# A change to a kernel

A Trainium2 kernel in Tile. Each change is traced through the code before it is run; then its result is given, and at the end why.

## The kernel

This version passes the check below. Parts that the changes do not touch are left out, as marked.

~~~python
from contextlib import ExitStack
import concourse.bass as bass
import concourse.tile as tile
from concourse import mybir
from concourse.masks import make_identity
from concourse._compat import with_exitstack
FP = mybir.dt.float32
FR = mybir.dt.float32r
AF = mybir.ActivationFunctionType
ALU = mybir.AluOpType
AX = mybir.AxisListType
PSUM = bass.MemoryType.PSUM
DRAM = bass.MemoryType.DRAM
P = 128
D = 512
NC = 4
T = 64
LK = 1601
LP = 1602
NKV = 8
G = 4
NT = 13
TAIL = LK - 12 * P
BLK = [(0, 384), (384, 384), (768, 384), (1152, 450)]
LB = 3
DIN = 1024
NCH = 8
NST = 16
HO = 1360
H8 = 170
NDN = 11
ISC = 128.0 ** -0.5
LAST_STAGE = 6
PINNED = ("vector", "scalar", "gpsimd")
WOB = 3
KVB, OB, MB = 4, 1, 1
VB, SB = 16, 11
VPLAN = ((), (0,), (1, 2), (3,), (4, 5), (6,), (7,), (8,), (9, 10), (11,), (12,), ())
KPLAN = (1, 2, None, 3, None, 0)
CPLAN = (0, 1, 2, None, None, 3)
AVPLAN = ((), (), (0, 1, 2, 3), (4, 5, 6, 7), (8, 9, 10, 11), (12,))
EXPLAN = ((0,), (1, 2), (3,), (4, 5), (6,), ())
BUFS = {"a2": 5, "lv": 3, "bc": 1, "xpad": 1, "b2": 5, "b4": 2, "w2": 3, "xr": 2}
BUFS_TAIL = {"a2": 6, "du": 2, "bc": 2, "xpad": 4, "s4": 11, "kb": 3, "b2": 8, "b4": 3, "w2": 12, "xr": 2}
def rows_of(t):
    return TAIL if t == 12 else P
class Late:
    def __init__(self, kernel, eng):
        self.kernel, self.tc, self.eng = kernel, kernel.tc, eng
    def __getattr__(self, name):
        f = getattr(self.eng, name)
        if not self.kernel.pinning:
            return f
        return lambda *a, **k: self.tc.keep_in_program_order(f(*a, **k))
class Side:
    def __init__(self, kernel, engines):
        self.nc = kernel.tc.nc
        self.late = {e: Late(kernel, getattr(self.nc, e)) for e in engines}
    def __getattr__(self, name):
        return self.late.get(name) or getattr(self.nc, name)
class Kernel:
    def __init__(self, ctx, tc, ins, out):
        self.ctx, self.tc, self.nc = ctx, tc, tc.nc
        self.i = ins
        self.out = out
        self.B = ins["x"].shape[0] // T
        self.n = 0
        self.pinning = True
        self.flush = False
    def nm(self, s):
        self.n += 1
        return f"{s}_{self.n}"
    def sb(self, tag, shape, dt=FP, bufs=None, pool=None):
        if pool is None:
            pool, bufs = self.ca if tag in MAMBA_TAGS else self.cp, bufs or self.bufs.get(tag)
            if tag in REST and self.tp and not self.tail:
                pool, bufs, tag = self.tp, REST[tag], tag + "_r"
        return pool.tile(shape, dt, name=self.nm(tag), tag=tag, bufs=bufs)
    def split(self, hi, lo, src, bias=None, eng=None):
        nc = self.nc
        eng = eng or nc.vector
        if bias is None:
            nc.scalar.copy(hi, src)
            eng.tensor_tensor(lo, src, hi.bitcast(FP), ALU.subtract)
        else:
            nc.scalar.activation(hi, src, AF.Identity, bias=bias)
            eng.scalar_tensor_tensor(lo, src, bias, hi.bitcast(FP), ALU.add, ALU.subtract)
    def rsqrt(self, out, v, eps, scale, pool, shape, big=None):
        nc = self.nc
        big = shape[1] > 1 if big is None else big
        w = self.sb("a2" if big else "rsq_w", shape, pool=None if big else pool)
        t = self.sb("a2" if big else "rsq_t", shape, pool=None if big else pool)
        eps = eps[: shape[0]]
        nc.scalar.activation(w, v, AF.Ln, bias=eps, scale=scale)
        nc.scalar.activation(w, w, AF.Exp, scale=-0.5)
        if big:
            nc.vector.tensor_scalar(t, v, scale, eps, ALU.mult, ALU.add)
            nc.vector.tensor_tensor(t, t, w, ALU.mult)
        else:
            nc.vector.scalar_tensor_tensor(t, v, eps, w, ALU.add, ALU.mult)
        nc.vector.scalar_tensor_tensor(t, t, -0.5, w, ALU.mult, ALU.mult)
        nc.vector.scalar_tensor_tensor(out, t, 1.5, w, ALU.add, ALU.mult)
    def recip(self, out, w):
        nc = self.nc
        nc.scalar.activation(out, w, AF.Ln)
        nc.scalar.activation(out, out, AF.Exp, scale=-1.0)
        nc.vector.tensor_tensor(w, w, out, ALU.mult)
        nc.vector.scalar_tensor_tensor(out, w, 2.0, out, ALU.subtract, ALU.mult, reverse0=True)
    def layernorm(self, out, x, n, pool):
        nc = self.nc
        st = self.sb("ln_st", [P, 6], pool=pool)
        mv = self.sb("ln_mv", [P, 2], pool=pool)
        rs = self.sb("ln_rs", [P, 1], pool=pool)
        nc.vector.bn_stats(st[:n], x)
        nc.vector.bn_aggr(mv[:n], st[:n])
        self.rsqrt(rs[:n], mv[:n, 1:2], self.eps5, 1.0, pool, [n, 1])
        nc.vector.tensor_scalar(out, x, mv[:n, 0:1], rs[:n], ALU.subtract, ALU.mult)
    def consts(self):
        nc, i = self.nc, self.i
        c = self.ctx.enter_context(self.tc.tile_pool(name="const", bufs=1))
        self.c = c
        self.ident = c.tile([P, P], FP, name="ident")
        make_identity(nc, self.ident)
        self.eps5 = c.tile([P, 1], FP, name="eps5")
        nc.gpsimd.memset(self.eps5, 1e-5)
        self.ones = c.tile([P, P], FP, name="ones")
        nc.gpsimd.memset(self.ones, 1.0)
        self.eps6 = c.tile([P, 1], FP, name="eps6")
        nc.gpsimd.memset(self.eps6, 1e-6)
        def ld(name, shape):
            t = c.tile(shape, FP, name="c_" + name)
            nc.sync.dma_start(out=t, in_=i[name])
            return t
        self.bq = ld("bq", [P, 32])
        self.bk = ld("bk", [P, NKV])
        self.bv = ld("bv", [P, NKV])
    def consts2(self):
        nc, i = self.nc, self.i
        c = self.c
        def ld(name, shape):
            t = c.tile(shape, FP, name="c_" + name)
            nc.sync.dma_start(out=t, in_=i[name])
            return t
        self.cw = ld("conv_w", [P, NCH, 4])
        self.cb = ld("conv_b", [P, NCH])
        self.bdt = ld("b_dt", [P, NCH])
        self.A = ld("A_log", [P, NCH, NST])
        self.Dp = ld("Dp", [P, NCH])
# ... lines 149 to 157 left out
    def scratch(self):
        d = self.ctx.enter_context(self.tc.tile_pool(name="scr", bufs=1, space=DRAM))
        self.d = d
        def t(name, shape):
            return d.tile(shape, FP, name="d_" + name)
        B = self.B
# ... lines 164 to 172 left out
        self.dn_s = [t(f"dn{c}", [P, D]) for c in range(NDN)]
        self.bc_s = [t(f"bc{g}", [32, P]) for g in range(B // 2)]
    def q_ln(self, p):
        nc, i = self.nc, self.i
        self.qp = p
        NQ = self.B * T
        self.qT = p.tile([P, 2, NC, NQ], FR, name="q_lnT", bufs=1)
# ... lines 180 to 203 left out
    def q_split(self, src, w, h=None):
        nc, p = self.nc, self.qp
        t = self.sb("q_w", [P, NC, w], pool=p, bufs=2)
        nc.sync.dma_start(out=t, in_=src)
        h = h or self.sb("q_wh", [P, 2, NC, w], FR, pool=p, bufs=2)
        self.split(h[:, 0], h[:, 1], t)
        return h
    def q_head(self, kv):
        nc, i, p = self.nc, self.i, self.qp
        NQ = self.B * T
        first = kv == 0
        wk = self.sb("wk", [P, 2, NC, P], FR, pool=self.xp, bufs=1) if first else None
        wk = self.q_split(i["Wk"][kv], P, wk)
# ... lines 217 to 245 left out
                wv = self.sb("wv", [P, 2, NC, 256], FR, pool=self.xp, bufs=1) if first else None
# ... lines 247 to 250 left out
    def x_ctx(self, b, k):
        nc = self.nc
        o, w = BLK[k]
        if k == LB:
            t = self.sb("cxt", [P, 2, NC, BLK[LB][1]], FR, pool=self.xp, bufs=1)
        else:
            t = self.sb("cxb", [P, 2, NC, BLK[0][1]], FR, pool=self.xp, bufs=3)
        for c in range(NC):
            st = self.sb("cst", [P, BLK[LB][1]], pool=self.xp, bufs=3)
            nc.sync.dma_start(out=st[:, :w], in_=self.i["ctxT"][b, c, :, o : o + w])
            self.split(t[:, 0, c, :], t[:, 1, c, :], st[:, :w], eng=nc.gpsimd)
        self.ctxb[(b, k)] = t
    def cblk(self, b, k):
        if (b, k) not in self.ctxb:
            self.x_ctx(b, k)
        return self.ctxb[(b, k)]
    def at(self, t):
        blk = min(t // 3, LB)
        return blk, (t - 3 * blk) * P
    def x_v(self, b, j, t):
        nc = self.nc
        if j not in self.wv_t:
            w = self.sb("wv", [P, 2, NC, 256], FR, pool=self.xp, bufs=1)
# ... lines 274 to 276 left out
        ps = self.px.tile([P, D], FP, name=self.nm("v_ps"), tag="kv", bufs=KVB)[:, :256]
# ... lines 278 to 288 left out
    def x_w(self, b, i):
        if (b, i) == (0, 0):
            self.wkt[(b, i)] = self.kpre[0]
            return
        w = self.sb("wk", [P, 2, NC, P], FR, pool=self.xp, bufs=1)
        self.nc.sync.dma_start(out=w.bitcast(FP), in_=self.wk_s[i])
        self.wkt[(b, i)] = w
    def x_q(self, b, i):
        q = self.sb("q", [P, 2, 256], FR, pool=self.xp, bufs=2)
        self.nc.sync.dma_start(out=q.bitcast(FP), in_=self.q_s[i][b].rearrange("p l g t -> p l (g t)"))
        self.q[(b, i)] = q
    def x_k(self, b, i, blk, w):
# ... lines 301 to 303 left out
        ps = self.px.tile([P, D], FP, name=self.nm("k_ps"), tag="kv", bufs=KVB)
# ... lines 305 to 312 left out
    def x_s(self, b, i, st):
        nc = self.nc
        q = self.q[(b, i)]
        S = self.S.setdefault((b, i), [])
# ... lines 317 to 319 left out
        for g in [(2 * st, 2 * st + 1)] + ([(12,)] if st == 5 else []):
            sp = self.px.tile([P, 2, 256], FP, name=self.nm("s_ps"), tag="kv", bufs=KVB)
# ... lines 322 to 338 left out
    def x_max(self, b, i):
        nc = self.nc
        m = self.mf.pop((b, i))
        ps = self.px.tile([P, 2, 256], FP, name=self.nm("m_ps"), tag="m", bufs=MB)
        for h in range(2):
            nc.tensor.transpose(ps[:, 0, h * P : (h + 1) * P], m[:, 0, h * P : (h + 1) * P], self.ident)
        col = self.sb("mc", [P, 2], pool=self.xp, bufs=2)
        nc.vector.tensor_reduce(col, ps[:, 0].rearrange("p (h k) -> p h k", k=P), AX.X, ALU.max, negate=True)
        self.mm[(b, i)] = (ps, col)
    def x_spread(self, b, i):
        ps, col = self.mm[(b, i)]
        for h in range(2):
            self.nc.tensor.matmul(
                ps[:, 1, h * P : (h + 1) * P], lhsT=col[:, h : h + 1].to_broadcast([P, P]), rhs=self.ident, start=True, stop=True
            )
    def x_exp(self, b, i, n):
        nc = self.nc
        ps = self.mm[(b, i)][0]
        S = self.S[(b, i)]
# ... lines 358 to 388 left out
    def x_av(self, b, i, ts):
        nc = self.nc
        if ts[0] == 0:
            self.o[(b, i)] = self.px.tile([P, 2, 256], FP, name=self.nm("o_ps"), tag="o", bufs=OB)
        ps = self.o[(b, i)]
        j, hc = i // 2, (i % 2) * P
        S = self.S[(b, i)]
        for t in ts:
            r = rows_of(t)
            nc.tensor.matmul(ps[:, 0], lhsT=self.v[(b, j, t)][:r, hc : hc + P], rhs=S[t // 2][:r, t % 2], start=t == 0, stop=t == NT - 1)
# ... lines 399 to 415 left out
            ot = self.sb("ot", [P, 1, G, 2, T], pool=self.xp, bufs=OTB)
            nc.scalar.activation(ot[:, 0, :, odd], oav, AF.Identity, bias=self.bv[:, i : i + 1])
        else:
            ot = self.sb("ot", [P, 2, G, 2, T], FR, pool=self.xp, bufs=OTB)
# ... lines 420 to 425 left out
    def x_wo(self, b, i):
        nc = self.nc
        if i == 0:
            x = self.xw.tile([P, D], FP, name=self.nm("x1"), tag="x1")
# ... lines 430 to 435 left out
        ot = self.ot.pop((b, i))
        ps = self.px.tile([P, D], FP, name=self.nm("w_ps"), tag="kv", bufs=KVB)
# ... lines 438 to 463 left out
        def k(u, blk):
            if u and (*u, blk) not in self.kt:
                self.kt[(*u, blk)] = self.x_k(*u, blk, self.wkt[u])
                return 2.13
            return 0
# ... lines 469 to 522 left out
    def total(self, src, tag):
        nc = self.nc
        n = src.shape[1]
        ps = self.acc()
        nc.tensor.matmul(ps[:, :n], lhsT=self.ones, rhs=src, start=True, stop=True)
        t = self.sb(tag, [P, n])
        nc.vector.tensor_copy(t, ps[:, :n])
        return t
    def prep(self):
        nc, i = self.nc, self.i
        self.consts2()
        def hilo(src, dst):
            w = self.sb("b2", [P, D])
            nc.sync.dma_start(out=w, in_=src)
            t = self.sb("b4", [P, 2, D], FR)
            self.split(t[:, 0], t[:, 1], w, eng=nc.gpsimd)
            nc.sync.dma_start(out=dst, in_=t.bitcast(FP))
# ... lines 540 to 544 left out
        for c in range(NC):
            w = self.sb("b2", [P, D])
            nc.sync.dma_start(out=w, in_=i["ffnT"][c])
            pos = self.sb("b2", [P, D])
            nc.vector.tensor_scalar(pos, w, 0.5, None, ALU.is_gt)
            nt = self.sb("b2", [P, D])
            nc.vector.scalar_tensor_tensor(nt, w, -0.5, pos, ALU.is_lt, ALU.subtract)
            t = self.sb("b4", [P, 2, D], FR)
            nc.scalar.activation(t[:, 0], nt, AF.Copy, scale=-1.0)
            nc.sync.dma_start(out=self.ffn_s[c], in_=t[:, 0].bitcast(FP))
            m = self.sb("b2", [P, D])
            nc.vector.tensor_tensor(m, t[:, 0].bitcast(FP), w, ALU.mult)
            nc.vector.tensor_reduce(acc[:, 0, c : c + 1], m, AX.X, ALU.add)
# ... lines 558 to 562 left out
        self.s_ffn = self.c.tile([P, 1], FP, name="s_ffn")
# ... lines 564 to 576 left out
        for m, name in enumerate(("w_gate", "w_up", "w_down")):
            for hf in range(2):
                w = self.sb("b2", [P, D])
                nc.sync.dma_start(out=w[:, :340], in_=i[name][:, hf * 340 : (hf + 1) * 340])
                r = self.sb("po_r", [P, 2])
# ... lines 582 to 586 left out
        self.oct = self.c.tile([P, 3], FP, name="s_oct")
        self.othr = self.c.tile([P, 2, 3], FP, name="s_othr")
# ... lines 589 to 593 left out
        def tern(m, src, sgn, dst, w, ko):
            wt = self.sb("b2", [P, D])
            nc.sync.dma_start(out=wt[:, :w], in_=src)
            pos = self.sb("b2", [P, D])
            nc.vector.tensor_scalar(pos[:, :w], wt[:, :w], self.othr[:, 0, m : m + 1], None, ALU.is_gt)
            nc.vector.scalar_tensor_tensor(pos[:, :w], wt[:, :w], self.othr[:, 1, m : m + 1], pos[:, :w], ALU.is_lt, ALU.subtract)
            t = self.sb("b2", [P, D], FR)
            o = ko[1]
            nk = w // o
# ... lines 603 to 618 left out
        for k in range(NKV):
            for g in range(G):
                hilo(i["Wo"][k * G + g], self.wo_s[k][:, g])
                yield 1.5
    def lnT(self, x, n, hl=True, tg="b2"):
        ln = self.sb(tg, [P, D])
        self.layernorm(ln, x, P, self.cp)
        return self.trT(ln, n, hl, tg)
    def trT(self, ln, n, hl=True, tg="b2"):
        nc = self.nc
        tp = self.acc().rearrange("p (c t) -> p c t", t=P)
        for c in range(NC):
            nc.tensor.transpose(tp[:, c, :], ln[:, c * P : (c + 1) * P], self.ident)
        if hl:
            r = self.sb("b4", [P, 2, NC, P], FR)
            self.split(r[:, 0], r[:, 1], tp)
            return lambda c, a: r[:, a, c, :]
        r = self.sb(tg, [P, NC, P], FP)
        nc.scalar.copy(r, tp)
        return lambda c, a: r[:, c, :]
    def acc(self):
        return self.pc.tile([P, D], FP, name=self.nm("acc"), tag="acc", bufs=self.accb)
    def silu(self, x, e, r):
        nc = self.nc
        nc.scalar.activation(e, x, AF.Exp, scale=-1.0)
        nc.vector.tensor_scalar(e, e, 1.0, 1e38, ALU.add, ALU.min)
        self.recip(r, e)
        nc.vector.tensor_tensor(x, x, r, ALU.mult)
    def lin(self, lt, wts, N=D, exact=False, tg="w2"):
        ps = self.acc()[:, :N]
        for c, w in enumerate(wts):
            self.mm3(ps, lambda a: lt(c, a), w, N, c == 0, c == len(wts) - 1, exact, tg)
        return ps
    def mm32(self, ps, x, wt, start, stop):
        w = self.sb("w2", [P, D])
        self.nc.sync.dma_start(out=w, in_=wt)
        self.nc.tensor.matmul(ps, lhsT=x, rhs=w, start=start, stop=stop)
    def mm3(self, ps, lhsT, wt, N, start, stop, exact=False, tg="w2"):
        nc = self.nc
        if exact:
# ... lines 659 to 672 left out
    def chain(self, gi, bs):
# ... lines 674 to 677 left out
        def ffn(x, xo):
            fb = self.sb("b2", [P, D])
            nc.sync.dma_start(out=fb, in_=i["ffn_b"])
            nc.gpsimd.tensor_tensor(fb, fb, x, ALU.add)
            ps = self.lin(self.lnT(x, n), self.ffn_s, exact=True)
            yield 6
            nc.vector.scalar_tensor_tensor(xo, ps, self.s_ffn, fb, ALU.mult, ALU.add)
            yield 3
# ... lines 686 to 688 left out
            lambda x, xo: self.xattn1(bs, x, xo),
            self.attn1,
            self.ffn1,
        ]
        for f in blocks[: LAST_STAGE - 1]:
            xo = self.sb("xr", [P, D])
            yield from f(x, xo)
            x = xo
        nc.sync.dma_start(out=self.out[r0 : r0 + n, :], in_=x)
    def mamba(self, gi, x, xo):
        nc, i = self.nc, self.i
        tail = self.tail
        lt = self.lnT(x, P, hl=False, tg="a2")
        u = self.sb(self.tv, [P, NCH, 2, T])
        gs = 2 if tail else 4
        def proj(m):
            w = self.sb(self.tw, [P, NC, P])
            nc.sync.dma_start(out=w, in_=i["W_inT"][m])
            ps = self.acc()
            for k in range(NC):
                nc.tensor.matmul(ps[:, :P], lhsT=w[:, k, :], rhs=lt(k, 0), start=k == 0, stop=k == NC - 1)
            return ps[:, :P].rearrange("p (b t) -> p b t", t=T)
        def gate(c, z):
            nc.scalar.copy(z[:, c % 4], proj(NCH + c))
            if c % gs == gs - 1:
                self.silu(z[:, c % 4 - gs + 1 : c % 4 + 1], self.sb("a2", [P, gs, 2, T]), self.sb("a2", [P, gs, 2, T]))
        for c in range(NCH):
            psv = proj(c)
            xp = self.sb("xpad", [P, 2, T + 3])
            nc.gpsimd.memset(xp[:, :, 0:3], 0.0)
            nc.scalar.copy(xp[:, :, 3:], psv)
            uc = u[:, c]
            nc.scalar.activation(uc, xp[:, :, 0:T], AF.Identity, bias=self.cb[:, c : c + 1], scale=self.cw[:, c, 0:1])
            if not tail:
                yield 1
            for t in range(1, 4):
                nc.vector.scalar_tensor_tensor(uc, xp[:, :, t : t + T], self.cw[:, c, t : t + 1], uc, ALU.mult, ALU.add)
            yield 2 if tail else 1
            if c % gs == gs - 1:
                self.silu(u[:, c - gs + 1 : c + 1], self.sb("a2", [P, gs, 2, T]), self.sb("a2", [P, gs, 2, T]))
                yield gs
        wx = self.sb(self.tw, [P, NCH, 64])
        nc.sync.dma_start(out=wx, in_=i["W_xT"])
        ps = self.acc()
        for c in range(NCH):
            nc.tensor.matmul(ps[:64, :P], lhsT=wx[:, c, :], rhs=u[:, c].rearrange("p b t -> p (b t)"), start=c == 0, stop=c == NCH - 1)
        sm = self.sb("sm", [64, P], bufs=1)
        nc.scalar.copy(sm, ps[:64, :P])
        sq = self.sb("a2", [64, P])
        nc.vector.tensor_tensor(sq, sm, sm, ALU.mult)
        ps2 = self.acc()
        nc.tensor.matmul(ps2[:64, :P], lhsT=self.rblk, rhs=sq, start=True, stop=True)
        rs = self.sb("a2", [64, P])
        self.rsqrt(rs, ps2[:64, :P], self.eps6, self.rmean, self.cp, [64, P])
        nc.vector.tensor_tensor(sm, sm, rs, ALU.mult)
        nc.sync.dma_start(out=self.bc_s[gi], in_=sm[32:64])
        yield 3
        if tail:
            z = self.sb(self.tv, [P, NCH, 2, T])
            for c in range(NCH):
                gate(c, z[:, c // 4 * 4 : c // 4 * 4 + 4])
                yield 1.5
        dt = self.sb(self.tv, [P, NCH, 2, T])
        for h in range(2):
            ps = self.acc()
            wdt = self.sb(self.tw, [32, D])
            nc.sync.dma_start(out=wdt, in_=i["W_dtT"][:, h * D : (h + 1) * D])
            for c in range(4):
                cs = slice(c * P, (c + 1) * P)
                nc.tensor.matmul(ps[:, cs], lhsT=wdt[:, cs], rhs=sm[:32], start=True, stop=True)
            for c in range(4):
                k = 4 * h + c
                nc.scalar.activation(dt[:, k], ps[:, c * P : (c + 1) * P].rearrange("p (b t) -> p b t", t=T), AF.Identity, bias=self.bdt[:, k : k + 1])
                if c % gs == gs - 1:
                    self.softplus(dt[:, k - gs + 1 : k + 1], [P, gs, 2, T], nc.vector if tail and k < SPV else nc.gpsimd)
                    yield gs * 2
        HS = self.hs
        nh = NST // HS
        dus = None if tail else self.sb(self.tv, [P, NCH, 2, T])
        def bcast(sh):
            bc = self.sb("bc", [P, 2, HS, 2, T])
            for a in range(2):
                r = a * NST + sh * HS
                nc.sync.dma_start(
                    out=bc[:, a].rearrange("p s b t -> p (s b t)"),
                    in_=self.bc_s[gi][r : r + HS].rearrange("r t -> (r t)")[None, :].to_broadcast([P, HS * P]),
                )
            return bc
        def scan(c, sh, bc):
            da = self.sb(self.td, [P, HS, 2, T])
            for s in range(HS):
                k = sh * HS + s
                nc.scalar.activation(da[:, s], dt[:, c], AF.Exp, scale=self.A[:, c, k : k + 1])
            nc.gpsimd.memset(da[:, :, :, 0:1], 0.0)
            du = dus[:, c]
            if sh == 0:
                nc.gpsimd.tensor_tensor(du, dt[:, c], u[:, c], ALU.mult)
            h = self.sb(self.ts, [P, HS, 2, T])
            nc.gpsimd.tensor_tensor(h, bc[:, 0], du[:, None].to_broadcast([P, HS, 2, T]), ALU.mult)
            yield 1
            hf, df = h.rearrange("p s b t -> p (s b t)"), da.rearrange("p s b t -> p (s b t)")
            nc.vector.tensor_tensor_scan(hf, df, hf, 0.0, ALU.mult, ALU.add)
            yield 1
            (nc.gpsimd if c % 2 else nc.vector).tensor_tensor(h, h, bc[:, 1], ALU.mult)
            yield 1
            y = da[:, 0]
            nc.vector.tensor_reduce(y.rearrange("p b t -> p (b t)"), h.rearrange("p s b t -> p (b t) s"), AX.X, ALU.add)
            nc.vector.scalar_tensor_tensor(u[:, c], u[:, c], self.Dp[:, c : c + 1] if sh == 0 else 1.0, y, ALU.mult, ALU.add)
            yield 1
        wps = None
        if tail:
            CS = 4
            bcs = [bcast(sh) for sh in range(nh)]
            das = [self.acc().rearrange("p (s b t) -> p s b t", s=CS, b=2) for _ in range(2)]
            for da in das:
                nc.scalar.activation(da[:, :, :, 0:1], self.ident[:, : 2 * CS].rearrange("p (s b o) -> p s b o", s=CS, o=1), AF.Copy, scale=0.0)
            hp = self.acc()
            yp = [self.acc() for _ in range(2)]
            wps = self.acc()
            def finish(c):
                uc = u[:, c]
                y = yp[c % 2][:, :P].rearrange("p (b t) -> p b t", t=T)
                nc.vector.scalar_tensor_tensor(uc, uc, self.Dp[:, c : c + 1], y, ALU.mult, ALU.add)
                nc.gpsimd.tensor_tensor(uc, uc, z[:, c], ALU.mult)
                self.mamba_out(c, uc, wps)
            for c in range(NCH):
                du = self.sb("du", [P, 2, T])
                nc.gpsimd.tensor_tensor(du, dt[:, c], u[:, c], ALU.mult)
                for k0 in range(0, NST, CS):
                    da = das[k0 // CS % 2]
                    for s in range(CS):
                        nc.scalar.activation(da[:, s, :, 1:], dt[:, c, :, 1:], AF.Exp, scale=self.A[:, c, k0 + s : k0 + s + 1])
                    bc, o = bcs[k0 // HS], k0 % HS
                    if o == 0:
                        h8 = self.sb(self.ts, [P, HS, 2, T])
                    h = h8[:, o : o + CS]
                    hf = h.rearrange("p s b t -> p (s b t)")
                    (nc.vector if c < HV else nc.gpsimd).tensor_tensor(h, bc[:, 0, o : o + CS], du[:, None].to_broadcast([P, CS, 2, T]), ALU.mult)
                    eng, hs = (nc.gpsimd, hf) if k0 == CS else (nc.vector, hp)
                    nc.vector.tensor_tensor_scan(hs, da.rearrange("p s b t -> p (s b t)"), hf, 0.0, ALU.mult, ALU.add)
                    eng.tensor_tensor(hf, hs, bc[:, 1, o : o + CS].rearrange("p s b t -> p (s b t)"), ALU.mult)
                    for s in range(CS):
                        nc.tensor.matmul(
                            yp[c % 2][:, :P], lhsT=self.ident, rhs=h[:, s].rearrange("p b t -> p (b t)"), start=k0 + s == 0, stop=k0 + s == NST - 1
                        )
                    if c and k0 == CS:
                        finish(c - 1)
                    yield 15 / 4
            finish(NCH - 1)
        else:
            for sh in range(nh):
                bc = bcast(sh)
                for c in range(NCH):
                    yield from scan(c, sh, bc)
            wps = self.acc()
            for c in range(NCH):
                if c % 4 == 0:
                    z = self.sb("a2", [P, 4, 2, T])
                gate(c, z)
                yield 0.8
                if c % 4 == 3:
                    uc = u[:, c - 3 : c + 1]
                    nc.vector.tensor_tensor(uc, uc, z, ALU.mult)
                    for k in range(c - 3, c + 1):
                        self.mamba_out(k, u[:, k], wps)
                        yield 1
        nc.vector.tensor_tensor(xo, wps, x, ALU.add)
    def mamba_out(self, c, uc, ps):
        yt = self.sb("a2", [P, 2, P], FR)
        self.split(yt[:, 0, :], yt[:, 1, :], uc.rearrange("p b t -> p (b t)"))
        self.mm3(ps, lambda a: yt[:, a, :], self.wout_s[c], D, c == 0, c == NCH - 1, tg=self.t4)
    def softplus(self, x, shape, eng):
        nc = self.nc
        z = self.sb("a2", shape)
        w = self.sb("a2", shape)
        l = self.sb("a2", shape)
        q = self.sb("a2", shape) if self.tail else w
        nc.scalar.activation(z, x, AF.Abs)
        nc.scalar.activation(z, z, AF.Exp, scale=-1.0)
        nc.vector.tensor_scalar(w, z, 1.0, None, ALU.add)
        nc.scalar.activation(l, w, AF.Ln)
        nc.vector.scalar_tensor_tensor(w, w, -1.0, z, ALU.add, ALU.subtract)
        nc.vector.tensor_tensor(l, l, w, ALU.subtract)
        eng.tensor_scalar(q, z, 1.0 / 3.0, -0.5, ALU.mult, ALU.add)
        eng.tensor_tensor(q, q, z, ALU.mult)
        eng.tensor_scalar(q, q, 1.0, None, ALU.add)
        eng.tensor_tensor(q, q, z, ALU.mult)
        nc.vector.tensor_tensor(q, q, l, ALU.subtract)
        nc.vector.scalar_tensor_tensor(q, z, 2e-3, q, ALU.is_lt, ALU.mult)
        nc.vector.tensor_tensor(l, l, q, ALU.add)
        nc.vector.scalar_tensor_tensor(x, x, 0.0, l, ALU.max, ALU.add)
    def xattn1(self, bs, x, xo):
        nc, i = self.nc, self.i
        lt = self.lnT(x, P, hl=False)
        GW = [(0, (256, 256)), (1, (256, 256)), (2, (192, 192)), (2, (194,))]
        SW = [512, 512, 577]
        TS = ((0, 4), (4, 8), (8, NT))
        def scores(k, b):
            q0 = k * T
            if self.tail:
                s = self.sb("bc", [T, LP])
                S = [s[:, :512], s[:, 512:1024], s[:, 1024:]]
            else:
                S = [self.sb("b2", [T, 512]), self.sb("b2", [T, 512]), self.sb("b2", [T, 578])]
            o = 0
            for m, ws in GW:
                ps = self.acc()
                e = 0
                for w in ws:
                    cx = self.sb(self.tc4, [P, NC, 256])
                    nc.sync.dma_start(out=cx[:, :, :w], in_=i["ctxT"][b, :, :, o + e : o + e + w].rearrange("c p k -> p c k"))
                    for c in range(2):
# ... lines 901 to 909 left out
                    if self.tail:
                        yield 2
                lo = self.sb("b2", [T, D])
                nc.scalar.copy(lo[:, :e], ps[T:, :e])
                so = o - 512 * m
# ... lines 915 to 923 left out
            for m in range(3):
                nc.scalar.activation(S[m][:, : SW[m]], S[m][:, : SW[m]], AF.Exp, bias=nm[:, 3:4], accum_out=sm2[:, m : m + 1])
            sm = sm2[:, 3:4]
            nc.vector.tensor_reduce(sm, sm2[:, 0:3], AX.X, ALU.add)
            nc.vector.reciprocal(sm, sm)
            yield 3
            return S, sm
        def values(k, b, S, sm):
            q0 = k * T
            pts = []
            for m, (t0, t1) in enumerate(TS):
                pt = self.sb("b2", [P, 5, T])
                tp = self.acc().rearrange("p (t q) -> p t q", q=T)
                for t in range(t0, t1):
# ... lines 938 to 946 left out
            for t in range(0, NT, 2):
                two = t + 1 < NT
                r = rows_of(t)
                cx = self.sb(self.tc4, [P, 2, D])
                if two:
                    nc.sync.dma_start(out=cx, in_=i["ctxN"][b, t * P : (t + 2) * P, :].rearrange("(u p) d -> p u d", p=P))
# ... lines 953 to 961 left out
            if not self.tail:
                yield NT
            ta = self.sb("b2", [T, D])
            nc.scalar.copy(ta, ps[T:])
            nc.vector.tensor_tensor(ta, ps[:T], ta, ALU.add)
            if q0 == 0:
                nc.vector.scalar_tensor_tensor(xo[:T], ta, sm, x[:T], ALU.mult, ALU.add)
            else:
                tb = self.sb("b2", [P, D])
                nc.scalar.activation(tb[q0 : q0 + T], ta, AF.Copy, scale=sm)
                nc.vector.tensor_tensor(xo[q0 : q0 + T], tb[q0 : q0 + T], x[q0 : q0 + T], ALU.add)
            yield 2
# ... lines 974 to 979 left out
        else:
            for k, b in enumerate(bs):
                S, sm = yield from scores(k, b)
                yield from values(k, b, S, sm)
    def attn1(self, x, xo):
        nc = self.nc
# ... lines 986 to 988 left out
        def proj(m):
            if not tail:
                return self.lin(lt, self.wat_s[m], tg=self.t4)
            ps = self.acc()
            for c in range(NC):
                self.mm32(ps, lt(c, 0), w32[m, c], c == 0, c == NC - 1)
            return ps
        tr = []
        for m in (1, 0):
            ps = proj(m)
            t1 = self.sb("b2", [P, D])
            nc.scalar.activation(t1, ps, AF.Copy, scale=self.rot[:, 0:1])
            r = self.sb("b2", [P, D])
            psv = ps.rearrange("p (d two) -> p d two", two=2)
            tv = t1.rearrange("p (d two) -> p d two", two=2)
            rv = r.rearrange("p (d two) -> p d two", two=2)
            nc.vector.scalar_tensor_tensor(rv[:, :, 0], psv[:, :, 1], self.rot[:, 1:2], tv[:, :, 0], ALU.mult, ALU.add)
            nc.vector.scalar_tensor_tensor(rv[:, :, 1], psv[:, :, 0], self.rot[:, 2:3], tv[:, :, 1], ALU.mult, ALU.add)
            tp = self.acc().rearrange("p (c t) -> p c t", t=P)
            for c in range(NC):
                nc.tensor.transpose(tp[:, c, :], r[:, c * P : (c + 1) * P], self.ident)
            t = self.sb(self.tl, [P, NC, P])
            nc.scalar.copy(t, tp)
            tr.append(t)
            yield 4
        kT, qT = tr
        ps = proj(2)
        vb = self.sb("b4", [P, 16, 2, 32])
        nc.gpsimd.memset(vb, 0.0)
        for h2 in range(2):
# ... lines 1019 to 1023 left out
        yield 4
        ot = self.sb("b4", [P, 1, NC, P]) if tail else self.sb("b4", [P, 2, NC, P], FR)
        def scores(c):
            sp = self.acc()
            spv = sp.rearrange("p (h t) -> p h t", t=T)
            if self.tail:
                nc.tensor.matmul(spv, lhsT=self.ident, rhs=self.causal[:, None, :].to_broadcast([P, 8, T]), start=True, stop=False)
            kbs = [self.sb(self.tk, [P, 8, T]) for _ in range(2)]
            for k, kb in enumerate(kbs):
                (nc.vector if self.tail and c == 0 and k else nc.gpsimd).tensor_tensor(
                    kb, kT[:, c, k * T : (k + 1) * T][:, None, :].to_broadcast([P, 8, T]), self.hmask[:, :, None].to_broadcast([P, 8, T]), ALU.mult
                )
            for k, kb in enumerate(kbs):
# ... lines 1037 to 1042 left out
                )
            s = self.sb("b2", [P, 8, T])
            m = self.sb("a1m", [P, 8], bufs=4)
            if self.tail:
# ... lines 1047 to 1057 left out
        def values(c, s):
            tp = self.acc().rearrange("p (k q) -> p k q", q=P)
            sf = s.rearrange("p h t -> p (h t)")
            for k in range(NC):
                nc.tensor.transpose(tp[:, k, :], sf[:, k * P : (k + 1) * P], self.ident)
            pT = self.sb("b2", [P, NC, P])
            nc.scalar.copy(pT, tp)
            op = self.acc()
# ... lines 1066 to 1073 left out
        def wo(c):
            if tail:
                self.mm32(ps, ot[:, 0, c], w32[3, c], c == 0, c == NC - 1)
            else:
                self.mm3(ps, lambda a: ot[:, a, c], self.wat_s[3][c], D, c == 0, c == NC - 1, tg=self.t4)
        ahead = self.ahead
        ss = []
# ... lines 1081 to 1097 left out
    def ffn1(self, x, xo):
# ... lines 1099 to 1102 left out
        def lins(o, w):
# ... lines 1104 to 1112 left out
            for m in range(2):
                ps = pss[m] if self.tail else self.lin(lt, [g[:, m, o : o + w] for g in self.gu_s], N=w, exact=True)
                t = self.sb("b2", [P, D])
                nc.scalar.activation(t[:, :w], ps, AF.Copy, scale=self.oct[:, m : m + 1])
                gu.append(t)
                yield 2
            gus[o] = gu
        def act(o, w):
            e = self.sb("b2", [P, D])
            h = gus[o][0]
            self.silu(h[:, :w], e[:, :w], self.sb("b2", [P, D])[:, :w])
            nc.vector.tensor_tensor(h[:, :w], h[:, :w], gus[o][1][:, :w], ALU.mult)
            yield 3
        def down(o, w):
            h = gus[o][0]
            nk = (w + P - 1) // P
            if w % P:
                nc.gpsimd.memset(h[:, w : nk * P], 0.0)
            tp = self.acc().rearrange("p (c t) -> p c t", t=P)
            for c in range(nk):
                nc.tensor.transpose(tp[:, c, :], h[:, c * P : (c + 1) * P], self.ident)
            ht = self.sb("b4", [P, 2, NC, P], FR)
            self.split(ht[:, 0, :nk], ht[:, 1, :nk], tp[:, :nk])
            for c in range(nk):
                cc = o // P + c
                self.mm3(dn, lambda a: ht[:, a, c, :], self.dn_s[cc], D, cc == 0, cc == NDN - 1, True, self.tn)
            yield 4
        cols = ((0, 512), (512, 512), (1024, 336))
        steps = FFN_TAIL if self.tail else tuple((f, k) for k in range(3) for f in "lad")
        for f, k in steps:
            yield from {"l": lins, "a": act, "d": down}[f](*cols[k])
        nc.vector.scalar_tensor_tensor(xo, dn, self.oct[:, 2:3], x, ALU.mult, ALU.add)
    def setup(self, **env):
        self.__dict__.update(env)
    def run(self):
        nc, tc, ctx = self.nc, self.tc, self.ctx
        nc.scalar.preload_act_table_set("natural_log_exp_and_others")
        self.setup(bufs=BUFS, accb=2, hs=4, tail=False, ahead=1, **TAGS)
        self.pc = ctx.enter_context(tc.tile_pool(name="pc", bufs=2, space=PSUM))
        xctx = ctx.enter_context(ExitStack())
        self.px = xctx.enter_context(tc.tile_pool(name="px", bufs=2, space=PSUM))
        self.consts()
        self.scratch()
        self.xw = ctx.enter_context(tc.tile_pool(name="xw", bufs=2))
        self.xp = xctx.enter_context(tc.tile_pool(name="xp", bufs=2))
        qctx = ctx.enter_context(ExitStack())
        self.q_ln(qctx.enter_context(tc.tile_pool(name="qp", bufs=2, side="right")))
        B = self.B
        sizes = GROUPS.get(B) or [1] * B
        groups, k = [], 0
        for m in sizes:
            groups.append(list(range(k, k + m)))
            k += m
        self.place = {b: (k * T, len(g) * T) for g in groups for k, b in enumerate(g)}
        side, self.tp = [], None
        def start(gen, now, cost, end):
            env = {k: getattr(self, k) for k in ENV}
            if not self.tail:
                env["nc"] = Side(self, PINNED)
            side.append({"gen": gen, "cost": cost, "got": 0.0, "t0": now, "end": end, "env": env})
        def advance(now):
            base = {k: getattr(self, k, None) for k in ENV}
            for c in list(side):
                self.setup(**c["env"])
                goal = c["cost"] * min(1.0, (now - c["t0"]) / max(c["end"] - c["t0"], 1e-9))
                if now >= c["end"]:
                    goal = 1e9
                while c["got"] < goal:
                    try:
                        c["got"] += next(c["gen"])
                    except StopIteration:
                        if PRINT_COST:
                            print("side", c["got"])
                        side.remove(c)
                        break
            self.setup(**base)
        gi, now, xdone = 0, 0.0, 0.0
        for cost, fin in self.x_all(list(range(B))):
            xdone += cost
            if not self.flush:
                advance(xdone / X_COST)
            if fin == 0:
                qctx.close()
                self.cp = ctx.enter_context(tc.tile_pool(name="cp", bufs=2, side="right"))
                actx = ctx.enter_context(ExitStack())
                self.ca = actx.enter_context(tc.tile_pool(name="ca", bufs=2, side="right"))
                start(self.prep(), xdone / X_COST, PREP_COST, PREP_END)
            if fin is not None and gi < len(groups) and groups[gi][-1] == fin:
                g = groups[gi]
                now = xdone / X_COST
                last = gi == len(groups) - 1
                if last:
                    self.pinning = False
                    xctx.close()
                    actx.close()
                    self.pc = ctx.enter_context(tc.tile_pool(name="pt", bufs=3, space=PSUM))
                    self.ca = self.cp = self.tp = ctx.enter_context(tc.tile_pool(name="tp", bufs=2))
                    self.setup(bufs=BUFS_TAIL, accb=6, hs=8, tail=True, ahead=2, **TAGS_TAIL)
                start(self.chain(gi, g), now, CHAIN_COST, now + SPAN[gi])
                if last:
                    side.insert(0, side.pop())
                gi += 1
        while side:
            now += 0.01
            advance(now)
TAGS = {"tw": "a2", "ts": "a2", "td": "a2", "tc4": "b4", "tk": "b2", "t4": "w2", "tl": "b2", "tn": "w2", "tv": "lv"}
TAGS_TAIL = {"tw": "w2", "ts": "s4", "td": "s4", "tc4": "s4", "tk": "kb", "t4": "s4", "tl": "s4", "tn": "w2", "tv": "s4"}
ENV = ("nc", "cp", "ca", "pc", "bufs", "accb", "hs", "tail", "ahead", *TAGS)
GROUPS = {8: [2, 2, 2, 2], 2: [2]}
SPAN = [3.1,3.1,2.6,0.2]
PREP_END = 2.8
MAMBA_TAGS = ("a2", "lv", "bc", "xpad", "sm")
FFN_TAIL = (("l", 0), ("l", 1), ("a", 0), ("l", 2), ("a", 1), ("d", 0), ("a", 2), ("d", 1), ("d", 2))
REST = {"w2":8,"b4":3}
OTB = 1
SPV, HV = 2, 1
X_COST = 236.0
PREP_COST = 168.0
PRINT_COST = False
CHAIN_COST = 377.0
@with_exitstack
def perceiver_kernel(ctx: ExitStack, tc: tile.TileContext, ins, out: bass.AP):
    Kernel(ctx, tc, ins, out).run()
def _oct():
    import numpy as np
    triples = [(1, 2, 3), (1, 4, 5), (1, 7, 6), (2, 4, 6), (2, 5, 7), (3, 4, 7), (3, 6, 5)]
    J = np.zeros((8, 8), np.int64)
    S = np.zeros((8, 8), np.float32)
    def put(j, i, k, s):
        J[i, k], S[i, k] = j, s
    put(0, 0, 0, 1.0)
    for i in range(1, 8):
        put(0, i, i, 1.0)
        put(i, 0, i, 1.0)
        put(i, i, 0, -1.0)
    for a, b, c in triples:
        for x, y, z in ((a, b, c), (b, c, a), (c, a, b)):
            put(x, y, z, 1.0)
            put(y, x, z, -1.0)
    return J, S
def _layout(inp):
    import numpy as np
    f = np.float32
    B = inp["x"].shape[0]
    r = {}
    r["x"] = inp["x"].reshape(B * T, D)
    cx = inp["ctx_4096"]
    r["ctxN"] = cx
    ct = np.zeros((B, D, LP), f)
    ct[:, :, :LK] = np.transpose(cx, (0, 2, 1))
    r["ctxT"] = ct.reshape(B, NC, P, LP)
    r["Wq"] = inp["L0_xattn_Wq"].reshape(NC, P, NKV, D).transpose(2, 1, 0, 3)
    r["bq"] = inp["L0_xattn_bq"].reshape(32, P).T
    wkv = inp["L0_xattn_Wkv"].reshape(NC, P, 2 * NKV * P)
    r["Wk"] = wkv[:, :, : NKV * P].reshape(NC, P, NKV, P).transpose(2, 1, 0, 3)
    r["Wv"] = wkv[:, :, NKV * P :].reshape(NC, P, NKV // 2, 256).transpose(2, 1, 0, 3)
    r["bk"] = inp["L0_xattn_bkv"][: NKV * P].reshape(NKV, P).T
    r["bv"] = inp["L0_xattn_bkv"][NKV * P :].reshape(NKV, P).T
    r["Wo"] = inp["L0_xattn_Wo"].reshape(32, P, D)
    r["bo"] = np.broadcast_to(inp["L0_xattn_bo"][None], (P, D))
    r["W_inT"] = inp["L0_attn_W_in"].reshape(16, P, NC, P).transpose(0, 3, 2, 1)
    r["W_inN"] = inp["L0_attn_W_in"].T.reshape(NC, P, 2 * DIN)
    r["conv_w"] = inp["L0_attn_conv_w"].reshape(NCH, P, 4).transpose(1, 0, 2)
    r["conv_b"] = inp["L0_attn_conv_b"].reshape(NCH, P).T
    r["W_xT"] = inp["L0_attn_W_x"].reshape(64, NCH, P).transpose(2, 1, 0)
    r["W_dtT"] = inp["L0_attn_W_dt"].T
    r["b_dt"] = inp["L0_attn_b_dt"].reshape(NCH, P).T
    r["A_log"] = inp["L0_attn_A_log"].reshape(NCH, P, NST).transpose(1, 0, 2)
    r["Dp"] = inp["L0_attn_D"].reshape(NCH, P).T
    r["W_outT"] = inp["L0_attn_W_out"].T.reshape(NCH, P, D)
    r["ffnT"] = inp["L0_ffn_weight"].T.reshape(NC, P, D)
    r["ffn_b"] = np.broadcast_to(inp["L0_ffn_bias"][None], (P, D))
    r["attnT"] = np.stack([inp["L1_attn_" + w].T.reshape(NC, P, D) for w in ("wq", "wk", "wv", "wo")])
    J, S = _oct()
    for name, key in (("gateM", "w_gate"), ("upM", "w_up")):
        w = inp["L1_ffn_" + key][J]
        r[name] = w.transpose(0, 3, 1, 2).reshape(NC, P, HO)
        r[key] = inp["L1_ffn_" + key].reshape(P, 680)
    w = inp["L1_ffn_w_down"][J].transpose(0, 3, 1, 2).reshape(HO, D)
    dn = np.zeros((NDN * P, D), f)
    dn[:HO] = w
    r["downM"] = dn.reshape(NDN, P, D)
    r["w_down"] = inp["L1_ffn_w_down"].reshape(P, 680)
    rows = np.arange(D) // 64
    r["sgn_in"] = (-S[rows]).reshape(NC, P, 8).transpose(1, 0, 2)
    sd = np.zeros((NDN * P, 8), f)
    sd[:HO] = -S[np.arange(HO) // H8]
    r["sgn_dn"] = sd.reshape(NDN, P, 8).transpose(1, 0, 2)
    t = np.tile(np.arange(T, dtype=f), 2)
    r["rot"] = np.stack([np.cos(t), -np.sin(t), np.sin(t)], axis=1).astype(f)
    q = np.tile(np.arange(T), 2)[:, None]
    r["causal"] = np.where(np.arange(T)[None] <= q, 0.0, -1e30).astype(f)
    r["hmask"] = (np.arange(P)[:, None] // 16 == np.arange(8)[None]).astype(f)
    grp = np.array([0] * 32 + [1] * 16 + [2] * 16)
    r["rblk"] = (grp[:, None] == grp[None]).astype(f)
    r["rmean"] = (1.0 / np.array([32.0] * 32 + [16.0] * 32))[:, None].astype(f)
    return {k: np.ascontiguousarray(v) for k, v in r.items()}
def kernel(**inputs):
    import numpy as _np
    import concourse.bacc as _bacc
    import concourse.tile as _tile
    from concourse import mybir as _mybir
    from concourse.bass_utils import run_bass_kernel_spmd as _run
    nc = _bacc.Bacc("TRN2", target_bir_lowering=False, num_devices=1)
    arrays, ins = {}, {}
    for name, a in _layout({k: _np.asarray(v) for k, v in inputs.items()}).items():
        arrays[f"in_{name}_dram"] = a
        ins[name] = nc.dram_tensor(f"in_{name}_dram", a.shape, _mybir.dt.from_np(a.dtype), kind="ExternalInput").ap()
    B = inputs["x"].shape[0]
    out = nc.dram_tensor("out_0_dram", (B * T, D), _mybir.dt.from_np(_np.dtype("float32")), kind="ExternalOutput").ap()
    with _tile.TileContext(nc, schedule_with_timeline_sim=True) as tc:
        perceiver_kernel(tc, ins, out)
    r = _run(nc, [arrays], core_ids=[0])
    return r.results[0]["out_0_dram"].reshape(B, T, D)
~~~

## The check

Each version is built for the chip and then run in the instruction-level simulator with its race detector on. The run must end, and the outputs must be finite and agree with the reference within bounds. A version can fail by a data race, a semaphore race, a deadlock, NaN or inf, wrong values, a read of memory that it has not written, or a refusal by the build. The simulator fills memory that was never written with NaN and refuses most reads of bytes that still belong to an earlier tile. Tile gives a tile its slot at its first write; tiles of one tag take their slots in the order in which the code first writes them, while other ready work may be reordered; a deadlock over slots is found when the kernel is built. The race detector takes semaphore waits and drains, with what follows from them, as order. Queue order serves between TensorE's matmuls and transposes, except in the row-tile case below; on another engine it does not order a compute instruction's write after an earlier compute instruction's read, whatever the distance. It also counts as data races, when nothing orders them, two engines on one PSUM bank and 32-partition quadrant, reads included; two matmuls from different row tiles of one tiling mode into one bank and quadrant; and two Pool instructions in which different Q7 cores both read or both write the same 16 partitions, the cores being counted from each operand's start partition. A wait on an engine's compute instruction covers its earlier compute instructions. Most reads of SBUF or PSUM bytes last written under another tensor's name are refused, padding included.

## Change 1, to the kernel above

~~~diff
--- before.py
+++ after.py
@@ -40,7 +40,7 @@
 CPLAN = (0, 1, 2, None, None, 3)
 AVPLAN = ((), (), (0, 1, 2, 3), (4, 5, 6, 7), (8, 9, 10, 11), (12,))
 EXPLAN = ((0,), (1, 2), (3,), (4, 5), (6,), ())
-BUFS = {"a2": 5, "lv": 3, "bc": 1, "xpad": 1, "b2": 5, "b4": 2, "w2": 3, "xr": 2}
+BUFS = {"d": 2, "a2": 3, "y": 2, "lv": 3, "bc": 1, "xpad": 1, "b2": 5, "b4": 2, "w2": 3, "xr": 2}
 BUFS_TAIL = {"a2": 6, "du": 2, "bc": 2, "xpad": 4, "s4": 11, "kb": 3, "b2": 8, "b4": 3, "w2": 12, "xr": 2}
 def rows_of(t):
     return TAIL if t == 12 else P
@@ -791,7 +791,7 @@
             yield 1
             (nc.gpsimd if c % 2 else nc.vector).tensor_tensor(h, h, bc[:, 1], ALU.mult)
             yield 1
-            y = da[:, 0]
+            y = self.sb("y", [P, 2, T])
             nc.vector.tensor_reduce(y.rearrange("p b t -> p (b t)"), h.rearrange("p s b t -> p (b t) s"), AX.X, ALU.add)
             nc.vector.scalar_tensor_tensor(u[:, c], u[:, c], self.Dp[:, c : c + 1] if sh == 0 else 1.0, y, ALU.mult, ALU.add)
             yield 1
@@ -1215,13 +1215,13 @@
         while side:
             now += 0.01
             advance(now)
-TAGS = {"tw": "a2", "ts": "a2", "td": "a2", "tc4": "b4", "tk": "b2", "t4": "w2", "tl": "b2", "tn": "w2", "tv": "lv"}
+TAGS = {"tw": "d", "ts": "a2", "td": "d", "tc4": "b4", "tk": "b2", "t4": "w2", "tl": "b2", "tn": "w2", "tv": "lv"}
 TAGS_TAIL = {"tw": "w2", "ts": "s4", "td": "s4", "tc4": "s4", "tk": "kb", "t4": "s4", "tl": "s4", "tn": "w2", "tv": "s4"}
 ENV = ("nc", "cp", "ca", "pc", "bufs", "accb", "hs", "tail", "ahead", *TAGS)
 GROUPS = {8: [2, 2, 2, 2], 2: [2]}
 SPAN = [3.1,3.1,2.6,0.2]
 PREP_END = 2.8
-MAMBA_TAGS = ("a2", "lv", "bc", "xpad", "sm")
+MAMBA_TAGS = ("d", "a2", "y", "lv", "bc", "xpad", "sm")
 FFN_TAIL = (("l", 0), ("l", 1), ("a", 0), ("l", 2), ("a", 1), ("d", 0), ("a", 2), ("d", 1), ("d", 2))
 REST = {"w2":8,"b4":3}
 OTB = 1
~~~

### Trace

1. Hunks in order.
- `BUFS`: SBUF tag "a2" goes from 5 slots to 3, and new tags "d" and "y" get 2 each. `BUFS_TAIL` is unchanged.
- `scan`: `y` was the view `da[:, 0]` and is now its own tile `self.sb("y", [P, 2, T])`, 512 B per partition.
- `TAGS`: "tw" and "td" move from "a2" to "d", while "ts" stays on "a2".
- `MAMBA_TAGS`: "d" and "y" join, so both land in pool `ca`.
No PSUM bank, semaphore or shape is altered.

2. Tag resolution outside the tail. `sb("d", ...)` finds the tag in `MAMBA_TAGS`, so the pool is `self.ca` with `self.bufs.get("d")` = 2. "y" resolves likewise to 2 and "a2" to 3. Neither new tag is in `REST`. In the tail, `TAGS_TAIL` never names "d", and `scan` is not called there, so no lookup with missing bufs arises.

3. The new `y`. `tensor_reduce` on Vector writes all 128 elements of `y` per partition, then `scalar_tensor_tensor` on Vector reads them under the same name. Both operands are SBUF fp32, and Tile tracks the read after write. With two slots, the third `y` waits for the first reader. The view `y.rearrange("p b t -> p (b t)")` matches the reduced 128 outputs. Nothing here is unwritten or unordered.

4. Tag "d", slot by slot. `proj` writes `w` (4 × 128 fp32 = 2048 B) and releases it after four matmuls. `wx`, `wdt` and `da` follow, each 2048 B. Each `da` is now released after the scan reads it, and no "d" tile is held while a second and third are needed. Two slots suffice.

5. Tag "a2": which tiles live long? `lt = self.lnT(x, P, hl=False, tg="a2")` makes `ln` and then, in `trT`, `r = self.sb(tg, [P, NC, P], FP)`, which the lambda returns. `proj` reads it through `lt(k, 0)`. Outside the tail, the last calls are `gate(c, z)` → `proj(NCH + c)`, after all scans. The release of `r` depends on all its accessors, so this tile keeps one "a2" slot through nearly the whole of `mamba`. Two slots remain for everything between.

6. First uses with two free slots. `ln` takes slot 0 and `r` takes slot 1, and `ln` is freed after its four transposes. The conv `silu` needs `e` and `r`: slots 2 and 0, held with `lt`, three in all. It fits for c = 3 and again for c = 7, each pair being released after the final multiply.

7. Next comes the norm of `sm`. `sq` takes one slot and is released by the `ps2` matmul. `self.rsqrt(rs, ps2[:64, :P], ..., [64, P])` has shape[1] = 128, so `big` is true and both `w` and `t` are "a2" tiles. First-write order is `w` (Ln activation), `t` (`tensor_scalar(t, v, scale, eps, ...)`), then `rs`, whose first write is `scalar_tensor_tensor(out, t, 1.5, w, ...)`. At that instruction `lt`, `w` and `t` fill 3 of 3 slots.

8. Can any of the three be freed first? `w` and `t` are operands of the very instruction that first writes `rs`, so neither can be released before it. `lt` is released only after the gate projections. Those need "a2" tiles of their own and follow `rs` in tag order: `softplus`, the scans' `h`, then `z`. Calling `tile()` for `rs` before `w` changes nothing, since the slot comes at first write. The cycle is closed: `rs` waits for a slot whose release comes after `rs`. With 5 slots the demand of 4 fitted.

9. The same shortage appears again in `softplus`, where `z`, `w` and `l` are all live (`q` is `w`) along with `lt`: 4 against 3. At the gates, `lt`, `z` and two `silu` tiles again make 4. These lie behind the first block.

10. Is the non-tail path taken? `GROUPS[8]` gives four groups, three of them with `tail=False`; with B = 2 the only group is the tail and these counts would not matter. The batch comes from the unseen `setup_inputs`. `SPAN` with four entries fits B = 8. The call to `mamba` lies in the omitted lines of `chain`, but `LAST_STAGE` = 6 and its printed signature place it in each group.

11. Space: "a2" plus "d" remain 5 slots of 2048 B, and "y" adds 1024 B. The total cannot be formed, because the lines of `x_s`, `mm3` and the constants are partly omitted.

12. Weighing. The slot cycle at `rs` is certain on every schedule for a non-tail group. A space refusal from 1 KiB more is only possible, and B = 2 would avoid the cycle. The forecast is a deadlock over "a2" slots, found at build.

Verdict before the run: it deadlocks (chance of passing: 4 in 100).

### Result

The version deadlocked.

~~~text
DeadlockException: Deadlock detected!
Tile x1_3129_16925 (needed by I-16926, InstDMACopy from kernel.py::431) is waiting for a slot of tag 'x1' of pool 'xw' (bufs=2); all of that tag's slots are held by x1_1863_10266, x1_668_4125.
Tile w2_2061_11369 (needed by I-11371, InstDMACopy from kernel.py::668) is waiting for a slot of tag 'w2' of pool 'cp' (bufs=3); all of that tag's slots are held by w2_2050_11328, w2_2051_11329, w2_2060_11368.
Tile a2_1364_7529 (needed by I-7537, InstTensorScalarPtr from kernel.py::54) is waiting for a slot of tag 'a2' of pool 'ca' (bufs=3); all of that tag's slots are held by a2_1232_6854, a2_1365_7530, a2_1366_7531.
Tile b2_1468_8082 (needed by I-8083, InstDMACopy from kernel.py::536) is waiting for a slot of tag 'b2' of pool 'cp' (bufs=5); all of that tag's slots are held by b2_1395_7684, b2_1424_7862, b2_1436_7920, b2_1450_7989, b2_1457_8022.
Tile cxb_2222_12173 (needed by I-12176, InstTensorCopy from kernel.py::83) is waiting for a slot of tag 'cxb' of pool 'xp' (bufs=3); all of that tag's slots are held by cxb_1657_9097, cxb_1674_9174, cxb_1686_9242.
Tile cst_2226_12186 (needed by I-12187, InstDMACopy from kernel.py::260) is waiting for a slot of tag 'cst' of pool 'xp' (bufs=3); all of that tag's slots are held by cst_2223_12174, cst_2224_12178, cst_2225_12182.
Tile wv_1986_10966 (needed by I-10967, InstDMACopy from kernel.py::274) is waiting for a slot of tag 'wv' of pool 'xp' (bufs=1); all of that tag's slots are held by wv_1858_10232.
Tile ot_1911_10544 (needed by I-10547, InstDMACopy from kernel.py::422) is waiting for a slot of tag 'ot' of pool 'xp' (bufs=1); all of that tag's slots are held by ot_1844_10164.
Tile wk_1955_10806 (needed by I-10807, InstDMACopy from kernel.py::294) is waiting for a slot of tag 'wk' of pool 'xp' (bufs=1); all of that tag's slots are held by wk_1889_10417.
[cut]
~~~

## Trying a fix

Steps 5, 7 and 8 found it: a2_1364_7529 is `rs`, waiting at kernel.py::54; a2_1232_6854 is the held `r` behind `lt`, a2_1365_7530 and a2_1366_7531 are `w` and `t`. Moving `lt` off "a2" also mends step 9's two shortages; the list is cut.

~~~diff
--- before.py
+++ after.py
@@ -699,5 +699,5 @@
         nc, i = self.nc, self.i
         tail = self.tail
-        lt = self.lnT(x, P, hl=False, tg="a2")
+        lt = self.lnT(x, P, hl=False, tg="a2" if tail else self.td)
         u = self.sb(self.tv, [P, NCH, 2, T])
         gs = 2 if tail else 4
~~~

Without `lt`, "a2" peaks at three: `w`, `t`, `rs`; `z`, `w`, `l`; gate `z` plus two `silu` tiles. Tag "d" holds `lt` and one of `w`, `wx`, `wdt` or `da`, each freed before the next, so two slots suffice. No slot is added, and the tail keeps "a2". What remains is the change's 1024 B for "y", or a left-out user of "a2" or "d". The fewer free "d" slots only order work more tightly. Chance of passing: 85 in 100.

The patched version passed the check.

The run confirms that the waits are gone and that 3 "a2" slots, 2 "d" slots and the "y" tiles fit in the build; the patched version was not run on a chip. In the patched version `ln` is a "d" tile too: it holds the slot beside `lt` until its four transposes have run, so the peak on "d" is still two. The line that the message gives, kernel.py::54, is the `return lambda` in `Late`; the names identify `rs`, which is made just before `rsqrt` makes `w` and `t`. The patch cures the fault. It gives up one "d" slot to `lt` through the gates, so a single slot is left for `da`, which the change gave two. `"a2": 4` would cover the counted peak too, for 2048 B more, untested.

## Why change 1 failed

The check states the rule: a tile takes its slot at its first write, and tiles of one tag are first written in code order. At each such write a tag therefore needs a slot for the tile being written and for every earlier tile that cannot be released before that write, operands of the writing instruction included. Before the change, "a2" had 5 slots for a counted peak of 4; the change left 3 and moved to "d" only tiles that need not be live at that peak. The other tags listed are likely work stalled behind it.

On a chip. The build stops while the instructions are being ordered, so no program exists and nothing reaches a chip.

The trace in hindsight. The forecast was right; steps 5, 7 and 8 decided it. The result settles step 10's doubt about the batch, since a tile of pool `ca` with bufs=3 is reached, so a non-tail group exists. Step 10 also rested on the omitted `mamba` call in `chain`. Step 11's space doubt was left open on omitted lines; the patched version keeps the same slot counts, "y" included, and builds. Step 9's shortages, in `softplus` and at the gates, were not reached in the first run; in the patched version each needs 3 "a2" slots and passes. Step 4's two "d" slots still suffice there with `lt` in one of them.

To carry over. When a tag is split and its slot count cut, count, at each instruction that first writes a tile of that tag, that tile and every earlier one that cannot be released before it, including the instruction's own operands and any tile kept alive by a closure such as `lt`.
